# A change to a kernel

A Trainium2 kernel in Tile. Each change is traced through the code before it is run; then its result is given, and at the end why.

## The inputs

The reference program's inputs, by name, type and shape:

~~~text
x: float32 [4, 512, 256]
ctx_1024: float32 [4, 1024, 256]
mask_BxSxS2_bf1: bool [4, 512, 1024]
L0_xattn_w_sim: float32 [768]
L0_xattn_b_sim: float32 [1]
L0_xattn_W_qv: float32 [1024, 256]
L0_xattn_b_qv: float32 [256]
L0_ffn_gate_w: float32 [12, 256]
L0_ffn_expert_bias: float32 [12]
L0_ffn_w1: float32 [8, 512, 256]
L0_ffn_w2: float32 [8, 256, 512]
L1_xattn_Wq: float32 [256, 256]
L1_xattn_Wkv: float32 [256, 512]
L1_xattn_Wo: float32 [256, 256]
L1_ffn_Wg: float32 [256, 8]
L1_ffn_alpha: float32 [8]
L1_ffn_ln_w: float32 [8, 256]
L1_ffn_ln_b: float32 [8, 256]
L1_ffn_fc1_w: float32 [8, 256, 1024]
L1_ffn_fc1_b: float32 [8, 1024]
L1_ffn_fc2_w: float32 [8, 1024, 256]
L1_ffn_fc2_b: float32 [8, 256]
~~~

## The kernel

This version passes the check below.

~~~python
from contextlib import ExitStack
import concourse.bass as bass
import concourse.tile as tile
from concourse import mybir
from concourse.masks import make_identity, make_upper_triangular
from concourse._compat import with_exitstack
F32 = mybir.dt.float32
BF16 = mybir.dt.bfloat16
I32 = mybir.dt.int32
U8 = mybir.dt.uint8
AF = mybir.ActivationFunctionType
ALU = mybir.AluOpType
AX = mybir.AxisListType
PSUM = bass.MemoryType.PSUM
P = 128
NB = 4
S = 512
NT = S // P
M = 1024
NJ = M // P
D = 256
NC = D // P
NH = 4
HD = 64
EX = 8
ET0 = 12
FF0 = 512
FF1 = 1024
EPS = 1e-5
REGION = NB * S
ROW = D + 2
TILES = NB * S * 2 // P + EX - 1
RING = 3
W1ROW = NC * FF1 + 2 * NC + FF1 // P
ATT_SCALE = 0.125
MASKED = 3.0e38
LEAST = -1.0e38
TAKEN = -3.0e38
GROUPS = ((28, 32), (35, 37))
@with_exitstack
def two_layers(ctx: ExitStack, tc: tile.TileContext, io, out):
    nc = tc.nc
    const = ctx.enter_context(tc.tile_pool(name="const", bufs=1))
    res = ctx.enter_context(tc.tile_pool(name="res", bufs=1))
    k8 = ctx.enter_context(tc.tile_pool(name="k8", bufs=6))
    big = ctx.enter_context(tc.tile_pool(name="big", bufs=2))
    k4 = ctx.enter_context(tc.tile_pool(name="k4", bufs=12))
    sm = ctx.enter_context(tc.tile_pool(name="sm", bufs=4))
    ps_s = ctx.enter_context(tc.tile_pool(name="ps_s", bufs=2, space=PSUM))
    ps_t = ctx.enter_context(tc.tile_pool(name="ps_t", bufs=2, space=PSUM))
    ps_m = ctx.enter_context(tc.tile_pool(name="ps_m", bufs=2, space=PSUM))
    dram = ctx.enter_context(tc.tile_pool(name="dram", bufs=1, space=bass.MemoryType.DRAM))
    def t8(shape, name, dt=F32):
        return k8.tile(shape, dt, tag="k8", name=name)
    def t4(shape, name, dt=F32):
        return k4.tile(shape, dt, tag="k4", name=name)
    def tbig(name):
        return big.tile([P, NJ, S], F32, tag="big", name=name)
    def tsmall(shape, tag, dt=F32):
        return sm.tile(shape, dt, tag=tag, name=tag, bufs=2 if tag[:3] in ("rt_", "tp_", "tt_") else None)
    def score_ps(name):
        return ps_s.tile([P, 2, 512], F32, tag="s", name=name)
    def tr_ps(name):
        return ps_t.tile([P, 512], F32, tag="t", name=name)
    def mm_ps(name):
        return ps_m.tile([P, 512], F32, tag="m", name=name)
    ident = const.tile([P, P], F32, tag="ident", name="ident")
    make_identity(nc, ident)
    ones = const.tile([P, P], F32, tag="ones", name="ones")
    nc.gpsimd.memset(ones, 1.0)
    eps = const.tile([P, 1], F32, tag="eps", name="eps")
    nc.gpsimd.memset(eps, EPS)
    desc_i = const.tile([P, ET0], I32, tag="desc_i", name="desc_i")
    nc.gpsimd.iota(desc_i, [[-1, ET0]], base=ET0, channel_multiplier=0)
    desc = const.tile([P, ET0], F32, tag="desc", name="desc")
    nc.gpsimd.tensor_copy(desc, desc_i)
    before = const.tile([P, P], F32, tag="before", name="before")
    make_upper_triangular(nc, before, 1.0, diag=False)
    token_i = const.tile([P, NB * NT + 1], I32, tag="token_i", name="token_i")
    nc.gpsimd.iota(token_i, [[P, NB * NT + 1]], base=0, channel_multiplier=1)
    token = const.tile([P, NB * NT + 1], F32, tag="token", name="token")
    nc.gpsimd.tensor_copy(token, token_i)
    spare = token[:, NB * NT : NB * NT + 1]
    spare_neg = const.tile([P, 1], F32, tag="spare_neg", name="spare_neg")
    nc.gpsimd.tensor_scalar(spare_neg, spare, -1.0, None, ALU.mult)
    base_i = const.tile([P, ET0], I32, tag="base_i", name="base_i")
    nc.gpsimd.iota(base_i, [[REGION, ET0]], base=0, channel_multiplier=0)
    base = const.tile([P, ET0], F32, tag="base", name="base")
    nc.gpsimd.tensor_copy(base, base_i)
    tile_i = const.tile([P, TILES], I32, tag="tile_i", name="tile_i")
    nc.gpsimd.iota(tile_i, [[1, TILES]], base=0, channel_multiplier=0)
    tile_f = const.tile([P, TILES], F32, tag="tile_f", name="tile_f")
    nc.gpsimd.tensor_copy(tile_f, tile_i)
    rows = dram.tile([EX * REGION, ROW], F32, tag="rows", name="rows")
    acc = dram.tile([NB * S + P, D], F32, tag="acc", name="acc")
    ys = dram.tile([2 * NB * S, D], F32, tag="ys", name="ys")
    zeros = t4([P, ROW], "zeros")
    nc.gpsimd.memset(zeros, 0.0)
    nc.gpsimd.dma_start(out=acc[NB * S :, :], in_=zeros[:, 0:D])
    def after(a, b, why):
        info = mybir.DependencyInfo(mybir.DependencyClass.Sync, mybir.DependencyReason.DATA)
        tc.add_manual_dep(a.ins, b.ins.name, info, reason=why)
    def small(name, shape, src):
        t = const.tile(shape, F32, tag=name, name=name)
        nc.scalar.dma_start(out=t, in_=src)
        return t
    x = []
    ctxT = []
    ctxn = {}
    def load_ctxn(b):
        t = t8([P, NJ, D], f"ctxn_{b}")
        nc.sync.dma_start(out=t, in_=io["ctx"][b].rearrange("(j p) d -> p j d", p=P))
        ctxn[b] = t
    for b in range(NB):
        t = res.tile([P, NT, D], F32, tag=f"x{b}", name=f"x_{b}")
        nc.sync.dma_start(out=t, in_=io["x"][b].rearrange("(t p) d -> p t d", p=P))
        x.append(t)
        if b == 0:
            wsim = small("wsim", [P, 3, NC], io["w_sim"])
            bsim = small("bsim", [P, 1], io["b_sim"].partition_broadcast(P))
        t = res.tile([P, NC, M], F32, tag=f"ctxT{b}", name=f"ctxT_{b}")
        last_load = nc.sync.dma_start(out=t, in_=io["ctxT"][b].rearrange("(c p) m -> p c m", p=P))
        ctxT.append(t)
        if b == 0:
            load_ctxn(0)
            wqv = t8([P, 8, D], "wqv")
            nc.sync.dma_start(out=wqv, in_=io["W_qv"].rearrange("(k p) d -> p k d", p=P))
    bqv = small("bqv", [P, D], io["b_qv"].partition_broadcast(P))
    wsim_row = small("wsim_row", [P, D], io["w_sim_row"].partition_broadcast(P))
    gate_w = small("gate_w", [P, NC, ET0], io["gate_wT"].rearrange("(c p) e -> p c e", p=P))
    gate_b = small("gate_b", [ET0, 1], io["expert_bias"])
    wg = small("wg", [P, NC, EX], io["Wg"].rearrange("(c p) e -> p c e", p=P))
    alpha = small("alpha", [P, EX], io["alpha"].partition_broadcast(P))
    fc2b = small("fc2b", [EX, D], io["fc2_b"])
    wq = small("wq", [P, NC, D], io["Wq"].rearrange("(c p) n -> p c n", p=P))
    wkv = small("wkv", [P, NC, 2 * D], io["Wkv"].rearrange("(c p) n -> p c n", p=P))
    wo = small("wo", [P, NC, D], io["Wo"].rearrange("(c p) n -> p c n", p=P))
    fills = []
    for e in range(EX):
        i = nc.gpsimd.dma_start(
            out=rows[e * REGION : (e + 1) * REGION, :].rearrange("(p k) r -> p k r", p=P),
            in_=zeros.unsqueeze(1).to_broadcast([P, REGION // P, ROW]),
        )
        after(i, last_load, "the first loads go before")
        fills.append(i)
    ys_fill = nc.gpsimd.dma_start(
        out=ys[:, :].rearrange("(p k) d -> p k d", p=P),
        in_=zeros[:, 0:D].unsqueeze(1).to_broadcast([P, 2 * NB * S // P, D]),
    )
    after(ys_fill, last_load, "the first loads go before")
    def layernorm(src, name):
        st = tsmall([P, NT, 6], "ln_st")
        mv = tsmall([P, NT, 2], "ln_mv")
        for t in range(NT):
            nc.vector.bn_stats(out=st[:, t, :], in_=src[:, t, :])
            nc.vector.bn_aggr(out=mv[:, t, :], in_=st[:, t, :])
        sd = tsmall([P, NT], "ln_sd")
        nc.scalar.activation(sd, mv[:, :, 1], AF.Sqrt, bias=eps)
        rs = tsmall([P, NT], "ln_rs")
        nc.vector.reciprocal(rs, sd)
        dst = t4([P, NT, D], name)
        for t in range(NT):
            nc.vector.tensor_scalar(
                dst[:, t, :], src[:, t, :], mv[:, t, 0:1], rs[:, t : t + 1], ALU.subtract, ALU.mult
            )
        return dst
    def transposed(src, name):
        for c in range(NC):
            pt = tr_ps(f"{name}_{c}")
            for t in range(NT):
                nc.tensor.transpose(pt[:, bass.ts(t, P)], src[:, t, bass.ts(c, P)], ident)
            yield c, pt
    def to_sbuf(dst, src, name):
        for c, pt in transposed(src, name):
            if c % 2 == 0:
                nc.vector.tensor_copy(dst[:, c, :], pt)
            else:
                nc.scalar.copy(dst[:, c, :], pt)
        return dst
    def softmax_exp(dst, src, scale, negmax):
        tot = tsmall([P, 1], "sx_tot")
        nc.scalar.activation(dst, src, AF.Exp, bias=negmax, scale=scale, accum_out=tot)
        rt = tsmall([P, 1], "sx_rt")
        nc.vector.reciprocal(rt, tot)
        nc.vector.tensor_scalar(dst, dst, rt, None, ALU.mult)
    def turn_probs(dst, p, t, name):
        for g in range(2):
            pt = tr_ps(f"{name}_{g}")
            for j in range(4):
                nc.tensor.transpose(pt[:, bass.ts(j, P)], p[:, bass.ts(4 * g + j, P)], ident)
            d = dst[:, 4 * g : 4 * g + 4, bass.ts(t, P)]
            s = pt.rearrange("p (j n) -> p j n", n=P)
            if g == 0:
                nc.vector.tensor_copy(d, s)
            else:
                nc.scalar.copy(d, s)
    def sim_prep(b):
        xn = layernorm(x[b], f"xn0_{b}")
        eT = t4([P, NC, S], f"eT_{b}")
        qT = t4([P, NC, S], f"q0T_{b}")
        for c, pt in transposed(xn, f"eTp_{b}"):
            nc.vector.tensor_copy(eT[:, c, :], pt)
            nc.vector.tensor_scalar(
                qT[:, c, :], eT[:, c, :], wsim[:, 2, c : c + 1], wsim[:, 1, c : c + 1], ALU.mult, ALU.add
            )
        negmax = tsmall([P, NT], "s0_negmax")
        r = tsmall([P, NT], "s0_r")
        for t in range(NT):
            junk = t4([P, D], f"junk_{b}_{t}")
            nc.vector.tensor_tensor_reduce(
                junk, xn[:, t, :], wsim_row, 1.0, 0.0, ALU.mult, ALU.add, r[:, t : t + 1]
            )
        nc.gpsimd.tensor_tensor(x[b], x[b], bqv.unsqueeze(1).to_broadcast([P, NT, D]), ALU.add)
        return dict(b=b, xn=xn, eT=eT, qT=qT, negmax=negmax, r=r)
    def sim_scores(st, t):
        b = st["b"]
        sp = score_ps(f"s0_{b}_{t}")
        for c in range(NC):
            for h in range(2):
                nc.tensor.matmul(
                    sp[:, h, :], st["qT"][:, c, bass.ts(t, P)], ctxT[b][:, c, bass.ts(h, 512)],
                    start=(c == 0), stop=(c == NC - 1),
                )
        spf = sp.rearrange("p h n -> p (h n)")
        nm = st["negmax"][:, t : t + 1]
        nc.vector.tensor_reduce(nm, spf, AX.X, ALU.max, negate=True)
        p = t4([P, M], f"p0_{b}_{t}")
        softmax_exp(p, spf, 1.0, nm)
        return p
    def sim_finish(st):
        b, xn, eT, aT = st["b"], st["xn"], st["eT"], st["aT"]
        mx = tsmall([P, NT], "b0_mx")
        nc.vector.scalar_tensor_tensor(mx, st["r"], bsim, st["negmax"], ALU.add, ALU.subtract)
        m1 = tsmall([P, 1], "b0_m1")
        nc.vector.tensor_reduce(m1, mx, AX.X, ALU.max)
        gp = tr_ps(f"g0_{b}")
        nc.tensor.transpose(gp[0:1, 0:P], m1, ident)
        g = tsmall([1, 1], "b0_g")
        nc.vector.tensor_reduce(g, gp[0:1, 0:P], AX.X, ALU.max, negate=True)
        hq = t4([P, NC, S], f"hqT_{b}")
        eh = t4([P, NC, S], f"ehT_{b}")
        def attend(c):
            op = mm_ps(f"hq_{b}_{c}")
            for j in range(NJ):
                nc.tensor.matmul(
                    op, ctxn[b][:, j, bass.ts(c, P)], aT[:, j, :], start=(j == 0), stop=(j == NJ - 1)
                )
            nc.scalar.copy(hq[:, c, :], op)
            nc.vector.tensor_tensor(eh[:, c, :], op, eT[:, c, :], ALU.mult)
        attend(0)
        yield
        bp = tr_ps(f"gb0_{b}")
        nc.tensor.matmul(bp[:, 0:1], ones[0:1, :], g, start=True, stop=True)
        gb = tsmall([P, 1], "b0_gb")
        nc.vector.tensor_copy(gb, bp[:, 0:1])
        eb = tsmall([P, NT], "b0_eb")
        es = tsmall([P, 1], "b0_es")
        nc.scalar.activation(eb, mx, AF.Exp, bias=gb, accum_out=es)
        attend(1)
        yield
        hp = tr_ps(f"hc0_{b}")
        nc.tensor.matmul(hp[0:1, D : D + 1], es, ones[:, 0:1], start=True, stop=True)
        for t in range(NT):
            nc.tensor.matmul(
                hp[0:1, 0:D], eb[:, t : t + 1], xn[:, t, :], start=(t == 0), stop=(t == NT - 1)
            )
        rt = tsmall([1, 1], "b0_rt")
        nc.vector.reciprocal(rt, hp[0:1, D : D + 1])
        hr = sm.tile([1, D], F32, tag="b0_hr", name=f"b0_hr_{b}", bufs=1)
        nc.vector.tensor_scalar(hr, hp[0:1, 0:D], rt, None, ALU.mult)
        ops = {}
        def products(t, k, last):
            if not last:
                ops[t] = mm_ps(f"hcq_{b}_{t}")[:, 0:D]
            op = ops[t]
            for c in range(NC):
                for i, (l, w) in enumerate(k):
                    nc.tensor.matmul(
                        op, l[:, c, bass.ts(t, P)], w(c), start=(not last and c == 0 and i == 0),
                        stop=(last and c == NC - 1),
                    )
        late = [(hq, lambda c: wqv[:, 2 + c, :]), (eh, lambda c: wqv[:, 4 + c, :])]
        for t in range(2):
            products(t, late, False)
        yield
        hp = tr_ps(f"hcc0_{b}")
        for c in range(NC):
            nc.tensor.matmul(hp[:, c : c + 1], hr[:, bass.ts(c, P)], ones[0:1, 0:1], start=True, stop=True)
        hc = tsmall([P, NC], "b0_hc")
        nc.vector.tensor_copy(hc, hp[:, 0:NC])
        weff = sm.tile([P, NC, D], F32, tag="weff", name=f"weff_{b}", bufs=1)
        for c in range(NC):
            nc.vector.scalar_tensor_tensor(
                weff[:, c, :], wqv[:, 6 + c, :], hc[:, c : c + 1], wqv[:, c, :], ALU.mult, ALU.add
            )
        for t in range(NT):
            if t >= 2:
                products(t, late, False)
            products(t, [(eT, lambda c: weff[:, c, :])], True)
            nc.vector.tensor_tensor(x[b][:, t, :], ops[t], x[b][:, t, :], ALU.add)
        yield
    def layer0_attention():
        st, ps, routes = {0: sim_prep(0)}, {}, []
        def scores(b, t):
            ps[t] = sim_scores(st[b], t)
        def turns(b, t):
            if t == 0:
                st[b]["aT"] = tbig(f"a0T_{b}")
            turn_probs(st[b]["aT"], ps.pop(t), t, f"a0t_{b}_{t}")
        load_ctxn(1)
        scores(0, 0)
        scores(0, 1)
        turns(0, 0)
        scores(0, 2)
        turns(0, 1)
        scores(0, 3)
        st[1] = sim_prep(1)
        turns(0, 2)
        turns(0, 3)
        for b in range(NB):
            more = b + 1 < NB
            fin = sim_finish(st[b])
            next(fin)
            if more:
                scores(b + 1, 0)
            if routes:
                next(routes[-1])
            next(fin)
            if more:
                scores(b + 1, 1)
            next(fin)
            if more:
                turns(b + 1, 0)
            next(fin)
            r = route_steps(L0, b)
            routes.append(r)
            next(r)
            if more:
                scores(b + 1, 2)
                turns(b + 1, 1)
                scores(b + 1, 3)
                if b + 2 < NB:
                    load_ctxn(b + 2)
                    st[b + 2] = sim_prep(b + 2)
                turns(b + 1, 2)
                next(r)
                next(r)
                turns(b + 1, 3)
                next(r)
        return r
    def ctx_room(k, shape, name):
        return res.tile(shape, F32, tag=f"ctxT{k}", name=name)
    def mha_kv(b):
        kT = ctx_room(0, [P, NC, M], "kT_2") if b == 2 else t8([P, NC, M], f"kT_{b}")
        for n in range(NC):
            for h in range(2):
                op = mm_ps(f"k_{b}_{n}_{h}")
                for c in range(NC):
                    nc.tensor.matmul(
                        op, wkv[:, c, bass.ts(n, P)], ctxT[b][:, c, bass.ts(h, 512)],
                        start=(c == 0), stop=(c == NC - 1),
                    )
                if h == 0:
                    nc.scalar.copy(kT[:, n, bass.ts(h, 512)], op)
                else:
                    nc.vector.tensor_copy(kT[:, n, bass.ts(h, 512)], op)
        v = ctx_room(1, [P, NJ, D], "v_2") if b == 2 else t8([P, NJ, D], f"v_{b}")
        for g in range(NJ // 2):
            op = mm_ps(f"v_{b}_{g}")
            for k in range(2):
                for c in range(NC):
                    nc.tensor.matmul(
                        op[:, bass.ts(k, D)], ctxT[b][:, c, bass.ts(2 * g + k, P)], wkv[:, c, D : 2 * D],
                        start=(c == 0), stop=(c == NC - 1),
                    )
            d = v[:, 2 * g : 2 * g + 2, :].rearrange("p j n -> p (j n)")
            if g % 2 == 0:
                nc.vector.tensor_copy(d, op)
            else:
                nc.scalar.copy(d, op)
        return dict(b=b, kT=kT, v=v)
    def mha_q(st):
        b = st["b"]
        mask = t4([P, NT, M], f"mask_{b}", U8)
        nc.gpsimd.dma_start(out=mask, in_=io["mask"][b].rearrange("(t p) m -> p t m", p=P))
        xn = layernorm(x[b], f"xn2_{b}")
        yield
        xT = to_sbuf(t4([P, NC, S], f"xn2T_{b}"), xn, f"xn2Tp_{b}")
        yield
        qT = t4([P, NC, S], f"q2T_{b}")
        for n in range(NC):
            op = mm_ps(f"q_{b}_{n}")
            for c in range(NC):
                nc.tensor.matmul(
                    op, wq[:, c, bass.ts(n, P)], xT[:, c, :], start=(c == 0), stop=(c == NC - 1)
                )
            if n == 0:
                nc.vector.tensor_copy(qT[:, n, :], op)
            else:
                nc.scalar.copy(qT[:, n, :], op)
        st.update(qT=qT, mask=mask)
        yield
    def mha_scores(st, n, t):
        b = st["b"]
        if n == 0:
            if t == 0:
                st["mbias"] = t8([P, NT, M], f"mbias_{b}", BF16)
            nc.vector.tensor_scalar(
                st["mbias"][:, t, :], st["mask"][:, t, :], 1.0, MASKED, ALU.subtract, ALU.mult
            )
        sps = [score_ps(f"s2_{b}_{n}_{t}_{r}") for r in range(2)]
        for k in range(2):
            for r in range(2):
                at = slice(r * HD, r * HD + HD)
                nc.tensor.matmul(
                    sps[r][:, k, :], st["qT"][at, n, bass.ts(t, P)], st["kT"][at, n, bass.ts(k, 512)],
                    start=True, stop=True,
                )
        ps = []
        tot = sm.tile([P, 2], F32, tag="s2_tot", name=f"s2_tot_{b}_{n}_{t}", bufs=6)
        for r in range(2):
            p = t4([P, M], f"p2_{b}_{n}_{t}_{r}")
            nm = tsmall([P, 1], "s2_nm")
            nc.vector.tensor_tensor_reduce(
                p, sps[r].rearrange("p h n -> p (h n)"), st["mbias"][:, t, :],
                -ATT_SCALE, -ATT_SCALE * LEAST, ALU.add, ALU.min, nm,
            )
            nc.scalar.activation(p, p, AF.Exp, bias=nm, scale=-1.0, accum_out=tot[:, r : r + 1])
            ps.append(p)
        nc.vector.reciprocal(tot, tot)
        return ps, tot
    def mha_turn(aT, p, name, ev):
        for g in range(2):
            pt = tr_ps(f"{name}_{g}")
            for j in range(4):
                nc.tensor.transpose(pt[:, bass.ts(j, P)], p[:, bass.ts(4 * g + j, P)], ident)
            d = aT[:, 512 * g : 512 * g + 512]
            if ev + g == 0:
                nc.vector.tensor_copy(d, pt)
            else:
                nc.scalar.copy(d, pt)
    def mha_turns(st, n, t, ps):
        b = st["b"]
        aT = tbig(f"a2T_{b}_{n}_{t}").rearrange("p (r k) s -> p r (k s)", r=2)
        for r, p in enumerate(ps):
            yield aT
            mha_turn(aT[:, r, :], p, f"a2t_{b}_{n}_{t}_{r}", r)
        yield
    def mha_values(st, n, t, aT, tot):
        b = st["b"]
        op2 = mm_ps(f"o_{b}_{n}_{t}")
        op = op2[:, 0:P]
        rs = sm.tile([P, 2, HD], F32, tag="s2_rs", name=f"s2_rs_{b}_{n}_{t}", bufs=3)
        nc.gpsimd.tensor_copy(rs, tot.unsqueeze(2).to_broadcast([P, 2, HD]))
        for j in range(NJ):
            for r in range(2):
                nc.tensor.matmul(
                    op[r * HD : r * HD + HD, :], st["v"][:, j, bass.ts(2 * n + r, HD)], aT[:, r, bass.ts(j, P)],
                    start=(j == 0), stop=(j == NJ - 1),
                )
        if n == 0:
            st["oT"] = sm.tile([P, NC, P], F32, tag="oT", name=f"oT_{b}_{t}", bufs=1)
        nc.tensor.transpose(op2[:, P : 2 * P], rs.rearrange("p r h -> p (r h)"), ident)
        rT = sm.tile([P, P], F32, tag="s2_rT", name=f"s2_rT_{b}_{n}_{t}", bufs=2)
        nc.scalar.copy(rT, op2[:, P : 2 * P])
        nc.vector.tensor_tensor(st["oT"][:, n, :], op, rT, ALU.mult)
    def mha_out(st, t):
        b = st["b"]
        op = mm_ps(f"wo_{b}_{t}")[:, 0:D]
        for c in range(NC):
            nc.tensor.matmul(op, st["oT"][:, c, :], wo[:, c, :], start=(c == 0), stop=(c == NC - 1))
        nc.vector.tensor_tensor(x[b][:, t, :], op, x[b][:, t, :], ALU.add)
    def layer1_attention(sts):
        units = []
        for _ in mha_q(sts[0]):
            pass
        for b in range(NB):
            units += [(b, t, n) for t in range(NT) for n in range(NC)]
        ps, aTs = {}, {}
        route, queries = None, None
        for i in range(len(units) + 4):
            if i < len(units):
                b, t, n = units[i]
                ps[i] = mha_scores(sts[b], n, t)
            if 0 <= i - 2 < len(units):
                b, t, n = units[i - 2]
                turns = mha_turns(sts[b], n, t, ps[i - 2][0])
                aTs[i - 2] = next(turns)
                next(turns)
            if 0 <= i - 4 < len(units):
                b, t, n = units[i - 4]
                if n == NC - 1:
                    mha_out(sts[b], t)
            if 0 <= i - 3 < len(units):
                b, t, n = units[i - 3]
                mha_values(sts[b], n, t, aTs.pop(i - 3), ps.pop(i - 3)[1])
            if route:
                next(route, None)
            if queries:
                next(queries, None)
            if 0 <= i - 2 < len(units):
                next(turns)
            b = i // (2 * NT) + 1
            if b < NB and i % (2 * NT) == 2:
                queries = mha_q(sts[b] if b in sts else sts.setdefault(b, mha_kv(b)))
                next(queries)
            b, k = divmod(i - 11, 2 * NT)
            if k == 0 and 0 <= b < NB:
                route = route_steps(L1, b)
                next(route)
        for _ in route:
            pass
    def top2(lg, ne, pick):
        shape = [P, NT, ne]
        by_e = desc[:, ET0 - ne :].unsqueeze(1).to_broadcast(shape)
        def over(v):
            return v.unsqueeze(2).to_broadcast(shape)
        m = []
        l = lg
        for k in range(2):
            mk = tsmall([P, NT], f"tp_m{k}")
            nc.vector.tensor_reduce(mk, l, AX.X, ALU.max)
            o = pick[:, k]
            nc.vector.tensor_tensor(o, l, over(mk), ALU.is_equal)
            nc.vector.tensor_tensor(o, o, by_e, ALU.mult)
            at = tsmall([P, NT], f"tp_at{k}")
            nc.vector.tensor_reduce(at, o, AX.X, ALU.max)
            nc.vector.tensor_tensor(o, o, over(at), ALU.is_equal)
            m.append(mk)
            if k == 0:
                l = tsmall(shape, "tp_l")
                nc.vector.scalar_tensor_tensor(l, o, TAKEN, lg, ALU.mult, ALU.add)
        d = tsmall([P, NT], "tp_d")
        nc.vector.tensor_tensor(d, m[1], m[0], ALU.subtract)
        e = tsmall([P, NT], "tp_e")
        nc.scalar.activation(e, d, AF.Exp)
        den = tsmall([P, NT], "tp_den")
        nc.vector.tensor_scalar(den, e, 1.0, None, ALU.add)
        w = tsmall([P, 2, NT], "tp_w")
        nc.vector.reciprocal(w[:, 0], den)
        nc.vector.tensor_tensor(w[:, 1], e, w[:, 0], ALU.mult)
        return w
    class Layer:
        def __init__(self, n, ne, nf, w, bias):
            self.n, self.ne, self.nf, self.w, self.bias = n, ne, nf, w, bias
            self.run = []
            self.state = {}
    L0 = Layer(0, ET0, FF0 // P, gate_w, gate_b)
    L1 = Layer(1, EX, FF1 // P, wg, None)
    scatters, row_loads, y_stores = [], [], []
    def route_norm(L, b):
        st = tsmall([P, NT, 6], "ln_st")
        mv = tsmall([P, NT, 2], "ln_mv")
        for t in range(NT):
            nc.vector.bn_stats(out=st[:, t, :], in_=x[b][:, t, :])
            nc.vector.bn_aggr(out=mv[:, t, :], in_=st[:, t, :])
        sd = tsmall([P, NT], "ln_sd")
        nc.scalar.activation(sd, mv[:, :, 1], AF.Sqrt, bias=eps)
        rs = tsmall([P, NT], "ln_rs")
        nc.vector.reciprocal(rs, sd)
        buf = t8([P, 2, NT, ROW], f"rowbuf{L.n}_{b}")
        if L.n == 0:
            xn = buf[:, 0, :, 0:D]
        else:
            xn = t4([P, NT, D], f"xn3_{b}")
            v2 = tsmall([P, NT], "rt_v2")
            nc.vector.tensor_tensor(v2, mv[:, :, 1], rs, ALU.mult)
            nc.vector.tensor_tensor(v2, v2, rs, ALU.mult)
            sd2 = tsmall([P, NT], "rt_sd2")
            nc.scalar.activation(sd2, v2, AF.Sqrt, bias=eps)
            rz = tsmall([P, NT], "rt_rz")
            nc.vector.reciprocal(rz, sd2)
        for t in range(NT):
            nc.vector.tensor_scalar(
                xn[:, t, :], x[b][:, t, :], mv[:, t, 0:1], rs[:, t : t + 1], ALU.subtract, ALU.mult
            )
        for k in range(2):
            for t in range(NT):
                if L.n == 1:
                    nc.gpsimd.tensor_scalar(buf[:, k, t, 0:D], xn[:, t, :], rz[:, t : t + 1], None, ALU.mult)
                elif k == 1:
                    nc.gpsimd.tensor_copy(buf[:, 1, t, 0:D], xn[:, t, :])
            at = token[:, b * NT : (b + 1) * NT]
            if L.n == 0 and k == 1:
                nc.gpsimd.tensor_scalar(buf[:, k, :, D], at, float(NB * S), None, ALU.add)
            else:
                nc.gpsimd.tensor_copy(buf[:, k, :, D], at)
        L.state[b] = dict(xn=xn, buf=buf)
    def route_steps(L, b):
        ne = L.ne
        route_norm(L, b)
        yield
        if L.n == 1:
            yield
        xT = to_sbuf(t4([P, NC, S], f"xn{L.n}rT_{b}"), L.state[b]["xn"], f"xn{L.n}rTp_{b}")
        yield
        lt_ps = mm_ps(f"lgT{L.n}_{b}")[0:ne, :]
        for c in range(NC):
            nc.tensor.matmul(lt_ps, L.w[:, c, :], xT[:, c, :], start=(c == 0), stop=(c == NC - 1))
        lt = t4([ET0, S], f"lgTs{L.n}_{b}")[0:ne, :]
        if L.bias is not None:
            nc.vector.tensor_scalar(lt, lt_ps, L.bias, None, ALU.add)
        else:
            nc.vector.tensor_copy(lt, lt_ps)
        yield
        lgp = mm_ps(f"lg{L.n}_{b}")[:, 0 : NT * ne].rearrange("p (t e) -> p t e", e=ne)
        for t in range(NT):
            nc.tensor.transpose(lgp[:, t, :], lt[:, bass.ts(t, P)], ident[0:ne, 0:ne])
        lg = tsmall([P, NT, ne], "rt_lg")
        nc.vector.tensor_copy(lg, lgp)
        st = L.state.pop(b)
        buf, xn = st["buf"], st["xn"]
        shape = [P, 2, NT, ne]
        pick = tsmall(shape, "rt_pick")
        w = top2(lg, ne, pick)
        cnt = tsmall([P, NT, ne], "rt_cnt")
        nc.vector.tensor_tensor(cnt, pick[:, 0], pick[:, 1], ALU.add)
        yield
        if L.n == 1:
            yield
        pp = mm_ps(f"pos{L.n}_{b}")
        at_ps = pp[:, 0 : NT * ne].rearrange("p (t e) -> p t e", e=ne)
        tot = pp[:, NT * ne : 2 * NT * ne].rearrange("p (t e) -> p t e", e=ne)
        nc.tensor.matmul(at_ps, before, cnt, start=True, stop=True)
        nc.tensor.matmul(tot, ones, cnt, start=True, stop=True)
        r = const.tile([P, NT + 1, ne], F32, tag=f"run{L.n}{b}", name=f"run{L.n}_{b}")
        nc.vector.tensor_copy(r[:, 0, :], L.run[b - 1] if b else base[:, 0:ne])
        for t in range(NT):
            nc.vector.tensor_tensor(r[:, t + 1, :], tot[:, t, :], r[:, t, :], ALU.add)
        L.run.append(r[:, NT, :])
        at = tsmall([P, NT, ne], "rt_atp")
        nc.vector.tensor_tensor(at, at_ps, r[:, 0:NT, :], ALU.add)
        tmp = tsmall(shape, "rt_tmp")
        nc.vector.tensor_tensor(tmp, pick, at.unsqueeze(1).to_broadcast(shape), ALU.mult)
        pos = tsmall([P, 2, NT], "rt_pos")
        nc.vector.tensor_reduce(pos, tmp, AX.X, ALU.add)
        pos_i = tsmall([P, 2, NT], "rt_posi", I32)
        nc.vector.tensor_copy(pos_i, pos)
        wk = tsmall([P, 2, NT], "rt_wk")
        if L.n == 0:
            nc.vector.tensor_copy(buf[:, :, :, D + 1], w)
            nc.vector.tensor_reduce(wk, pick[:, :, :, EX:], AX.X, ALU.add)
            nc.vector.tensor_tensor(wk, wk, w, ALU.mult)
            wz = tsmall([P, NT], "rt_wz")
            nc.vector.tensor_tensor(wz, wk[:, 0], wk[:, 1], ALU.add)
        else:
            al = alpha.unsqueeze(1).unsqueeze(1).to_broadcast(shape)
            tmp2 = tsmall(shape, "rt_tmp2")
            nc.vector.tensor_tensor(tmp2, pick, al, ALU.mult)
            nc.vector.tensor_reduce(wk, tmp2, AX.X, ALU.add)
            nc.vector.tensor_tensor(wk, wk, w, ALU.mult)
            nc.vector.tensor_copy(buf[:, :, :, D + 1], wk)
        for k in range(2):
            for t in range(NT):
                i = nc.gpsimd.indirect_dma_start(
                    out=rows[:, :],
                    out_offset=bass.IndirectOffsetOnAxis(ap=pos_i[:, k, t : t + 1], axis=0),
                    in_=buf[:, k, t, :], in_offset=None,
                    bounds_check=EX * REGION - 1, oob_is_err=False,
                )
                if scatters:
                    tc.declare_no_dep(i.ins, group="rows", reason="no two tokens have the same row")
                for f in fills + row_loads:
                    after(i, f, "the rows are filled, and those of the other layer read, before")
                tc.add_to_no_dep_group("rows", i.ins)
                scatters.append(i)
        if L.n == 0:
            for t in range(NT):
                xs = x[b][:, t, :]
                nc.vector.scalar_tensor_tensor(xs, xn[:, t, :], wz[:, t : t + 1], xs, ALU.mult, ALU.add)
            yield
            return
        nc.vector.tensor_tensor(pick, pick, wk.unsqueeze(3).to_broadcast(shape), ALU.mult)
        comb = tsmall([P, NT, EX], "rt_comb")
        nc.vector.tensor_tensor(comb, pick[:, 0], pick[:, 1], ALU.add)
        yield
        cp = tr_ps(f"cT_{b}")
        for k in range(NT):
            nc.tensor.transpose(cp[0:EX, bass.ts(k, P)], comb[:, k, :], ident)
        cT = t4([EX, S], f"combT_{b}")
        nc.scalar.copy(cT, cp[0:EX, :])
        yield
        for k in range(0, NT, 2):
            op = mm_ps(f"b2_{b}_{k}")
            for j in range(2):
                nc.tensor.matmul(
                    op[:, bass.ts(j, D)], cT[:, bass.ts(k + j, P)], fc2b, start=True, stop=True
                )
            xs = x[b][:, k : k + 2, :]
            nc.vector.tensor_tensor(xs, op.rearrange("p (j d) -> p j d", d=D), xs, ALU.add)
        nc.sync.dma_start(out=acc[b * S : (b + 1) * S, :].rearrange("(t p) d -> p t d", p=P), in_=x[b])
        yield
    def tile_table(L):
        lim = L.run[NB - 1][:, 0:EX]
        big_shape = [P, TILES, EX]
        n = tsmall([P, EX], "tt_n")
        nc.vector.tensor_tensor(n, lim, base[:, 0:EX], ALU.subtract)
        nc.vector.tensor_scalar(n, n, float(P - 1), None, ALU.add)
        n_i = tsmall([P, EX], "tt_ni", I32)
        nc.vector.tensor_copy(n_i, n)
        nc.vector.tensor_scalar(n_i, n_i, 7, None, ALU.logical_shift_right)
        nt = tsmall([P, EX], "tt_nt")
        nc.vector.tensor_copy(nt, n_i)
        c = tsmall([P, EX], "tt_c")
        nc.vector.tensor_copy(c[:, 0:1], nt[:, 0:1])
        for e in range(1, EX):
            nc.vector.tensor_tensor(c[:, e : e + 1], c[:, e - 1 : e], nt[:, e : e + 1], ALU.add)
        past = t4(big_shape, f"tt_past{L.n}")
        nc.vector.tensor_tensor(
            past, c.unsqueeze(1).to_broadcast(big_shape), tile_f.unsqueeze(2).to_broadcast(big_shape), ALU.is_le
        )
        ef = const.tile([P, TILES], F32, tag="tt_ef", name=f"tt_ef{L.n}")
        nc.vector.tensor_reduce(ef, past, AX.X, ALU.add)
        nc.vector.tensor_scalar(ef, ef, float(EX - 1), None, ALU.min)
        step = tsmall([P, EX], "tt_step")
        nc.vector.tensor_scalar(step, nt, float(-P), float(REGION), ALU.mult, ALU.add)
        tmp = t4(big_shape, f"tt_tmp{L.n}")
        nc.vector.tensor_tensor(tmp, past, step.unsqueeze(1).to_broadcast(big_shape), ALU.mult)
        off = const.tile([P, TILES], F32, tag="tt_off", name=f"tt_off{L.n}")
        nc.vector.tensor_reduce(off, tmp, AX.X, ALU.add)
        nc.vector.scalar_tensor_tensor(off, tile_f, float(P), off, ALU.mult, ALU.add)
        tab = const.tile([P, 3, TILES], I32, tag="tab", name=f"tab{L.n}")
        nc.vector.tensor_copy(tab[:, 0, :], ef)
        nc.vector.tensor_scalar(tab[:, 1, :], off, float(EX * REGION - P), None, ALU.min)
        nc.vector.tensor_scalar(tab[:, 2, 0:RING], ef[:, 0:RING], 0.0, None, ALU.not_equal)
        nc.vector.tensor_tensor(tab[:, 2, RING:], ef[:, RING:], ef[:, 0 : TILES - RING], ALU.not_equal)
        dl = tsmall([P, EX], "tt_dl")
        nc.vector.tensor_tensor(dl[:, 0 : EX - 1], lim[:, 1:], lim[:, 0 : EX - 1], ALU.subtract)
        nc.vector.tensor_scalar(dl[:, EX - 1 :], lim[:, EX - 1 :], -1.0, None, ALU.mult)
        nc.vector.tensor_tensor(tmp, past, dl.unsqueeze(1).to_broadcast(big_shape), ALU.mult)
        left = const.tile([P, TILES], F32, tag="tt_left", name=f"tt_left{L.n}")
        nc.vector.tensor_reduce(left, tmp, AX.X, ALU.add)
        nc.vector.tensor_tensor(left, left, off, ALU.subtract)
        nc.vector.tensor_scalar(left, left, lim[:, 0:1], None, ALU.add)
        valid = const.tile([P, TILES], F32, tag="tt_valid", name=f"tt_valid{L.n}")
        nc.vector.tensor_scalar(valid, left, token[:, 0:1], None, ALU.is_gt)
        aside = const.tile([P, TILES], F32, tag="tt_aside", name=f"tt_aside{L.n}")
        if L.n == 0:
            past_ys = float(2 * NB * S)
            nc.vector.tensor_scalar(aside, valid, -past_ys, past_ys, ALU.mult, ALU.add)
        else:
            nc.vector.tensor_scalar(aside, valid, spare_neg, spare, ALU.mult, ALU.add)
        total = const.tile([1, 1], I32, tag="tt_total", name=f"tt_total{L.n}")
        nc.vector.tensor_copy(total, c[0:1, EX - 1 :])
        return tab, valid, aside, total
    def ring_slots(L):
        slots = []
        if L.n == 0:
            for s in range(RING):
                if s % 2 == 0:
                    t = tbig(f"w0s_{s}").rearrange("p (h w) n -> p h (w n)", w=2)
                h = 2 * (s % 2)
                slots.append((t[:, h, :], t[:, h + 1, :]))
        else:
            for s in range(RING):
                w1 = res.tile([P, W1ROW], F32, tag=f"ctxT{s}", name=f"w1s_{s}")
                w2 = t8([P, FF1 // P * D], f"w2s_{s}")
                slots.append((w1, w2))
        for s in range(RING):
            for part in range(2):
                ring_load(L, slots[s], part, slice(0, 1))
        return slots
    def ring_load(L, slot, part, e, **kw):
        src = io[f"w{part + 1}p{L.n}"][e].rearrange("a p f -> p (a f)")
        nc.sync.dma_start(out=slot[part], in_=src, **kw)
    def moe(L, slots):
        nf, n = L.nf, L.n
        ff = nf * P
        tab, valid, aside, total = tile_table(L)
        rts, tos, hTs, aTs, regs = {}, {}, {}, {}, {}
        def reg(k, i, hi):
            return nc.values_load(
                tab[0:1, k, i : i + 1], engines=[mybir.EngineType.SP], min_val=0, max_val=hi,
                skip_runtime_bounds_check_because="the table is clamped to this range where it is made",
            )
        def load_rows(i):
            rt = t4([P, ROW], f"row{n}_{i}")
            ld = nc.sync.dma_start(out=rt, in_=rows[bass.ds(reg(1, i, EX * REGION - P), P), :])
            for sc in scatters:
                after(ld, sc, "a tile's rows come from any of them")
            row_loads.append(ld)
            rts[i] = rt
        def load_w(i, part):
            if part == 0:
                regs[i] = (reg(0, i, EX - 1), reg(2, i, 1))
            e, chg = regs[i]
            ring_load(L, slots[i % RING], part, bass.ds(e, 1), cond=chg, bounds_check="skip_entire_dma")
        def turn(i):
            w1 = slots[i % RING][0]
            to = sm.tile([P, 1], I32, tag="to", name=f"to{n}_{i}", bufs=6)
            nc.vector.scalar_tensor_tensor(
                to, rts[i][:, D : D + 1], valid[:, i : i + 1], aside[:, i : i + 1], ALU.mult, ALU.add
            )
            tos[i] = to
            pt = tr_ps(f"ht{n}_{i}")
            hT = t4([P, NC, P], f"hT{n}_{i}")
            for c in range(NC):
                nc.tensor.transpose(pt[:, bass.ts(c, P)], rts[i][:, bass.ts(c, P)], ident)
            if n == 0:
                nc.vector.tensor_copy(hT.rearrange("p c n -> p (c n)"), pt[:, 0:D])
            else:
                for c in range(NC):
                    at = NC * ff + c
                    nc.vector.tensor_scalar(
                        hT[:, c, :], pt[:, bass.ts(c, P)], w1[:, at : at + 1], w1[:, at + NC : at + NC + 1],
                        ALU.mult, ALU.add,
                    )
            hTs[i] = hT
        def up(i):
            w1 = slots[i % RING][0]
            hT = hTs.pop(i)
            hp = score_ps(f"hp{n}_{i}")
            aT = t4([P, nf, P], f"aT{n}_{i}") if n == 0 else tbig(f"aT{n}_{i}")[:, :, 0:P]
            for f in range(nf):
                o = hp[:, f // 4, bass.ts(f % 4, P)]
                for c in range(NC):
                    nc.tensor.matmul(
                        o, w1[:, c * ff + f * P : c * ff + f * P + P], hT[:, c, :],
                        start=(c == 0), stop=(c == NC - 1),
                    )
            if n == 0:
                nc.scalar.activation(aT.rearrange("p f n -> p (f n)"), hp[:, 0, :], AF.Silu)
            else:
                for f in range(nf):
                    at = NC * ff + 2 * NC + f
                    nc.scalar.activation(
                        aT[:, f, :], hp[:, f // 4, bass.ts(f % 4, P)], AF.Gelu_apprx_tanh, bias=w1[:, at : at + 1]
                    )
            aTs[i] = aT
        def down(i):
            w2 = slots[i % RING][1]
            aT = aTs.pop(i)
            rt = rts.pop(i)
            to = tos.pop(i)
            op = mm_ps(f"y{n}_{i}")[:, 0:D]
            for f in range(nf):
                nc.tensor.matmul(
                    op, aT[:, f, :], w2[:, f * D : f * D + D], start=(f == 0), stop=(f == nf - 1)
                )
            y = t4([P, D], f"yw{n}_{i}")
            nc.vector.tensor_scalar(y, op, rt[:, D + 1 : D + 2], None, ALU.mult)
            where = bass.IndirectOffsetOnAxis(ap=to[:, 0:1], axis=0)
            if n == 0:
                st = nc.gpsimd.indirect_dma_start(
                    out=ys[:, :], out_offset=where, in_=y, in_offset=None,
                    bounds_check=2 * NB * S - 1, oob_is_err=False,
                )
                if y_stores:
                    tc.declare_no_dep(st.ins, group="ys", reason="no two tiles have the same row")
                    after(st, ys_fill, "the rows are filled before")
                tc.add_to_no_dep_group("ys", st.ins)
                y_stores.append(st)
            else:
                nc.gpsimd.indirect_dma_start(
                    out=acc[:, :], out_offset=where, in_=y, in_offset=None,
                    bounds_check=NB * S + P - 1, oob_is_err=True, compute_op=ALU.add,
                )
        def run(lo, hi, at=None):
            for i in range(lo, min(lo + 2, hi)):
                load_rows(i)
            for i in range(lo, min(lo + RING, hi)):
                for part in range(2):
                    load_w(i, part)
            turn(lo)
            for i in range(lo, hi + 1):
                if i < hi:
                    if i + 2 < hi:
                        load_rows(i + 2)
                    up(i)
                    if i + RING < hi:
                        load_w(i + RING, 0)
                    if i + 1 < hi:
                        turn(i + 1)
                if i > lo:
                    down(i - 1)
                    if i - 1 + RING < hi:
                        load_w(i - 1 + RING, 1)
                if i == at:
                    used.append(
                        nc.values_load(
                            total[0:1, 0:1], engines=None, min_val=0, max_val=TILES,
                            skip_runtime_bounds_check_because="at most TILES: one tile of each expert is not full",
                        )
                    )
        def rest(k):
            if k == len(GROUPS[n]):
                return
            lo = GROUPS[n][k]
            with tc.If(used[0] > lo):
                run(lo, GROUPS[n][k + 1] if k + 1 < len(GROUPS[n]) else TILES)
                rest(k + 1)
        used = []
        run(0, GROUPS[n][0], 8)
        rest(0)
    def layer0_experts(route):
        slots = ring_slots(L0)
        sts = {0: mha_kv(0)}
        for _ in route:
            pass
        sts[1] = mha_kv(1)
        moe(L0, slots)
        sts[2] = mha_kv(2)
        for b in range(NB):
            y = t8([P, 2, NT, D], f"yb_{b}")
            for k in range(2):
                at = (k * NB + b) * S
                ld = nc.sync.dma_start(out=y[:, k], in_=ys[at : at + S, :].rearrange("(t p) d -> p t d", p=P))
                for i in y_stores:
                    after(ld, i, "a token's rows come from any of them")
            for k in range(2):
                nc.vector.tensor_tensor(x[b], y[:, k], x[b], ALU.add)
        return sts
    def layer1_experts():
        moe(L1, ring_slots(L1))
        nc.sync.dma_start(
            out=out.rearrange("b s d -> (b s) d").rearrange("(q r) d -> q (r d)", q=16),
            in_=acc[0 : NB * S, :].rearrange("(q r) d -> q (r d)", q=16),
        )
    with tc.manual_schedule(engines={mybir.EngineType.PE}):
        route = layer0_attention()
        with tc.manual_schedule(engines={mybir.EngineType.SP}):
            sts = layer0_experts(route)
        layer1_attention(sts)
        with tc.manual_schedule(engines={mybir.EngineType.SP}):
            layer1_experts()
def _layouts(i):
    import numpy as np
    def a(name):
        return np.asarray(i[name])
    def cols(v):
        v = v.reshape(*v.shape[:-1], v.shape[-1] // P, P)
        return np.moveaxis(v, -1, 0)
    def chunks(v):
        e, r, n = v.shape
        return v.reshape(e, r // P, P, n).transpose(0, 2, 1, 3).reshape(e, P, r // P * n)
    ctx = a("ctx_1024")
    return {
        "x": a("x"),
        "ctx": ctx,
        "ctxT": ctx.transpose(0, 2, 1),
        "mask": a("mask_BxSxS2_bf1").view(np.uint8),
        "w_sim": cols(a("L0_xattn_w_sim").reshape(3, D)),
        "b_sim": a("L0_xattn_b_sim"),
        "W_qv": a("L0_xattn_W_qv"),
        "b_qv": a("L0_xattn_b_qv"),
        "w_sim_row": a("L0_xattn_w_sim")[0:D],
        "gate_wT": a("L0_ffn_gate_w").T,
        "expert_bias": a("L0_ffn_expert_bias").reshape(ET0, 1),
        "w1p0": chunks(a("L0_ffn_w1").transpose(0, 2, 1)),
        "w2p0": chunks(a("L0_ffn_w2").transpose(0, 2, 1)),
        "Wq": a("L1_xattn_Wq"),
        "Wkv": a("L1_xattn_Wkv"),
        "Wo": a("L1_xattn_Wo"),
        "Wg": a("L1_ffn_Wg"),
        "alpha": a("L1_ffn_alpha"),
        "w1p1": np.concatenate(
            [
                chunks(a("L1_ffn_fc1_w")),
                chunks(a("L1_ffn_ln_w")[:, :, None]),
                chunks(a("L1_ffn_ln_b")[:, :, None]),
                chunks(a("L1_ffn_fc1_b")[:, :, None]),
            ],
            axis=2,
        ),
        "w2p1": chunks(a("L1_ffn_fc2_w")),
        "fc2_b": a("L1_ffn_fc2_b"),
    }
def kernel(**inputs):
    import numpy as np
    import concourse.bacc as bacc
    from concourse.bass_utils import run_bass_kernel_spmd
    nc = bacc.Bacc("TRN2", target_bir_lowering=False, num_devices=1)
    arrays, io = {}, {}
    for name, v in _layouts(inputs).items():
        v = np.ascontiguousarray(v)
        arrays[f"in_{name}"] = v
        io[name] = nc.dram_tensor(f"in_{name}", v.shape, mybir.dt.from_np(v.dtype), kind="ExternalInput").ap()
    out = nc.dram_tensor("out", (NB, S, D), F32, kind="ExternalOutput").ap()
    with tile.TileContext(nc) as tc:
        two_layers(tc, io, out)
    r = run_bass_kernel_spmd(nc, [arrays], core_ids=[0])
    return r.results[0]["out"]
~~~

## The check

Each version is built for the chip and then run in the instruction-level simulator with its race detector on. The run must end, and the outputs must be finite and agree with the reference within bounds. A version can fail by a data race, a semaphore race, a deadlock, NaN or inf, wrong values, a read of memory that it has not written, or a refusal by the build. The simulator fills memory that was never written with NaN and refuses most reads of bytes that still belong to an earlier tile. Tile gives a tile its slot at its first write; tiles of one tag take their slots in the order in which the code first writes them, while other ready work may be reordered; a deadlock over slots is found when the kernel is built.

## Change 1, to the kernel above

~~~diff
--- before.py
+++ after.py
@@ -194,8 +194,10 @@
                 nc.vector.tensor_copy(d, s)
             else:
                 nc.scalar.copy(d, s)
-    def sim_prep(b):
-        xn = layernorm(x[b], f"xn0_{b}")
+    def sim_norm(b):
+        return dict(b=b, xn=layernorm(x[b], f"xn0_{b}"))
+    def sim_prep(st):
+        b, xn = st["b"], st["xn"]
         eT = t4([P, NC, S], f"eT_{b}")
         qT = t4([P, NC, S], f"q0T_{b}")
         for c, pt in transposed(xn, f"eTp_{b}"):
@@ -203,15 +205,17 @@
             nc.vector.tensor_scalar(
                 qT[:, c, :], eT[:, c, :], wsim[:, 2, c : c + 1], wsim[:, 1, c : c + 1], ALU.mult, ALU.add
             )
-        negmax = tsmall([P, NT], "s0_negmax")
+        nc.gpsimd.tensor_tensor(x[b], x[b], bqv.unsqueeze(1).to_broadcast([P, NT, D]), ALU.add)
+        st.update(eT=eT, qT=qT, negmax=tsmall([P, NT], "s0_negmax"))
+    def sim_rows(st):
+        b, xn = st["b"], st["xn"]
         r = tsmall([P, NT], "s0_r")
         for t in range(NT):
             junk = t4([P, D], f"junk_{b}_{t}")
             nc.vector.tensor_tensor_reduce(
                 junk, xn[:, t, :], wsim_row, 1.0, 0.0, ALU.mult, ALU.add, r[:, t : t + 1]
             )
-        nc.gpsimd.tensor_tensor(x[b], x[b], bqv.unsqueeze(1).to_broadcast([P, NT, D]), ALU.add)
-        return dict(b=b, xn=xn, eT=eT, qT=qT, negmax=negmax, r=r)
+        st["r"] = r
     def sim_scores(st, t):
         b = st["b"]
         sp = score_ps(f"s0_{b}_{t}")
@@ -300,54 +304,63 @@
             nc.vector.tensor_tensor(x[b][:, t, :], ops[t], x[b][:, t, :], ALU.add)
         yield
     def layer0_attention():
-        st, ps, routes = {0: sim_prep(0)}, {}, []
+        st, ps = {0: sim_norm(0)}, {}
         def scores(b, t):
             ps[t] = sim_scores(st[b], t)
         def turns(b, t):
             if t == 0:
                 st[b]["aT"] = tbig(f"a0T_{b}")
             turn_probs(st[b]["aT"], ps.pop(t), t, f"a0t_{b}_{t}")
+        def step():
+            if route is not None:
+                next(route)
+        sim_prep(st[0])
+        st[1] = sim_norm(1)
         load_ctxn(1)
         scores(0, 0)
         scores(0, 1)
+        sim_rows(st[0])
         turns(0, 0)
         scores(0, 2)
         turns(0, 1)
         scores(0, 3)
-        st[1] = sim_prep(1)
+        sim_prep(st[1])
         turns(0, 2)
         turns(0, 3)
+        route = None
         for b in range(NB):
             more = b + 1 < NB
             fin = sim_finish(st[b])
             next(fin)
+            if b + 2 < NB:
+                st[b + 2] = sim_norm(b + 2)
+            step()
             if more:
                 scores(b + 1, 0)
-            if routes:
-                next(routes[-1])
             next(fin)
+            step()
             if more:
                 scores(b + 1, 1)
             next(fin)
             if more:
                 turns(b + 1, 0)
             next(fin)
-            r = route_steps(L0, b)
-            routes.append(r)
-            next(r)
+            step()
             if more:
+                sim_rows(st[b + 1])
                 scores(b + 1, 2)
                 turns(b + 1, 1)
                 scores(b + 1, 3)
                 if b + 2 < NB:
                     load_ctxn(b + 2)
-                    st[b + 2] = sim_prep(b + 2)
+                    sim_prep(st[b + 2])
+            step()
+            if more:
                 turns(b + 1, 2)
-                next(r)
-                next(r)
                 turns(b + 1, 3)
-                next(r)
-        return r
+            route = route_steps(L0, b)
+            next(route)
+        return route
     def ctx_room(k, shape, name):
         return res.tile(shape, F32, tag=f"ctxT{k}", name=name)
     def mha_kv(b):
~~~

### Trace

1. The hunks, in order.
 - `sim_prep` splits: `sim_norm(b)` makes `xn` (k4, `ln_*` tags); `sim_prep(st)` takes `xn` and makes `eT`, `qT` (k4).
 - The `bqv` add on `x[b]` and the `s0_negmax` tile stay in `sim_prep`; the four `junk` reductions into `s0_r` move to `sim_rows(st)`, stored as `st["r"]`.
 - `layer0_attention`: `sim_norm(1)` moves before the first scores; `sim_norm(b + 2)` goes after the first `next(fin)`; a single `route` is driven by `step()`, four calls per trip, and the new route starts at the trip's end. Tags touched: k4 (12), k8 (6), big (2), PSUM `s`, `t`, `m` (2 each), and the small tags.

2. Names and keys. Does each stage find its dictionary entries? `sim_scores` reads `st["qT"]`, `st["negmax"]`; `sim_finish` reads `xn, eT, aT, r, negmax`. For b=0: `sim_norm(0)`, `sim_prep(st[0])`, scores, `sim_rows(st[0])`, then finish. For b=1: norm and prep before the loop, `sim_rows(st[1])` in trip 0 before `sim_finish(st[1])` in trip 1. For b=2: norm in trip 0, prep in trip 0 after `scores(1, 3)`, `scores(2, 0)` in trip 1, rows in trip 1. For b=3: norm and prep in trip 1, rows in trip 2. Each key is set before its read. `step` reads `route` as a closure cell, first called after `route = None`.

3. Generator counts. `route_steps` for L0 yields after norm (1), `to_sbuf` (2), logits (3), top2 (4), scatter and residual (5). At the end of trip b comes yield 1; trip b+1 has `step()` after fin 1, fin 2, fin 4 and after the `sim_prep` block, giving yields 2, 3, 4, 5. No sixth `next` falls on a spent generator, because `route` is replaced straight after the fifth. Trip 0 steps do nothing. Trip 3 takes route 2 through 5 and leaves route 3 at yield 1, and `layer0_experts` drains it with `for _ in route`, as its caller needs. `sim_finish` has four yields and is advanced four times. `L.run[b - 1]` is appended in yield 5, before route b can reach its own.

4. Values in `x[b]`. Could the bias enter the normalisation? `layernorm` reads `x[b]` in `sim_norm`; the Pool add comes later in code, in `sim_prep`, so Tile records the write after those reads. Could route statistics see an incomplete x? `route_norm` now runs at the end of trip b, after fin 4 writes every `x[b][:, t, :]`. Step 5 of route b then adds `xn * wz` to `x[b]` in trip b+1, whose other work touches only x[b+1] and x[b+3]. The sums are unchanged.
 `r` needs `xn` only, and `wsim_row` is loaded beforehand; the moved reduction is the same expression.

5. k4, 12 slots: do longer `xn` and route lives fill it? Counting in code order, with `zeros` freed by fills that depend only on earlier loads.
 Before the loop: xn0, eT0, qT0, xn1 = 4; p00, p01 = 6; one junk at a time = 7 by life. `turns(0, 0)` drops one, `scores(0, 2)` adds one. After `scores(0, 3)`, qT0 is dead: xn0, eT0, xn1, p02, p03, then eT1, qT1 = 7; after the turns 5.
 Trip 0: hq0, eh0 = 7, xn2 = 8, p10 = 9, p11 = 10; fin 3 ends xn0, `turns(1, 0)` ends p10.
 Even if `zeros` still sat there, 11.
 Trip 1: xn1, eT1, xn2, eT2, qT2 = 5; hq1, eh1 = 7; xn3 = 8; step 2 writes xn0rT_0 = 9; p20 = 10; step 3 reads xn0rT in matmuls and then writes lgTs, so 11 for a moment at most by life, 10 after; p21 = 11. Then fin 3 ends xn1 and `turns(2, 0)` ends p20 = 9. fin 4 ends eT1, hq1, eh1; step 4 ends lgTs.

6. The rest of that peak. After step 4 of trip 1: xn2, eT2, qT2, xn3, p21 = 5; junk, p22, p23 pass, and eT3, qT3 bring it to 7 or 8.
 Trip 2 has no `sim_norm(4)`: xn2, eT2, xn3, eT3, qT3, hq2, eh2, a route tile, p30, p31 = 10. Trip 3 holds xn3, eT3, hq3, eh3 and a route tile. The greatest is 11 of 12, so each first write has a slot freed by earlier code; with PE held to program order, running in code order is a legal completion.

7. PSUM `m`, two slots. fin 3 leaves `hcq_b_0` and `hcq_b_1` open until fin 4: does a moved step request a third in between? Between those two `next(fin)` calls stands only `turns(b + 1, 0)`, which uses tag `t`. Step 3 (`lgT`) runs after fin 2, when both `hq` tiles have been read; step 4 (`lg`) after fin 4; step 5 (`pos`) later. In fin 4, t=2 asks for a slot after t=0 has been added into x. No third holder appears.
 Tag `t`: step 2's two tiles are copied out within the step, and gp, bp, hp are all read before their own stage yields, `hp` through `hr`. Tag `s`: each score tile is read by the reduction and the exponential in the same call.
 The accumulation groups across fin 3 and fin 4 stay alone in their banks, so no foreign start clears their written-bits; the Trainium skill's PSUM page says such a clear covers the whole bank in the written quadrants.

8. k8, 6 slots. Order: ctxn_0, wqv, ctxn_1, ctxn_2, rowbuf0_0, ctxn_3, rowbuf0_1 and so on. In trip 1 the live ones are wqv, ctxn_1 until attend(1), ctxn_2, rowbuf0_0, ctxn_3: 5 at most. rowbuf0_0 ends with the step 5 scatter and residual before rowbuf0_1 is written. Going into the experts: rowbuf0_3, kT_0, v_0, then route 3 is drained before kT_1. That fits.
 big: a0T_b dies at attend(1), a0T_{b+1} begins at `turns(b + 1, 0)`; two slots serve.

9. Small tags. `ln_*` have four and end within one norm; the interleaved route norms use them in turn. `s0_negmax` and `s0_r` overlap for two batches at most, out of 4. `rt_*` and `tp_*` have two, and only one route is ever between steps 4 and 5. `weff` and `b0_hr` with one slot stay inside a single `sim_finish`.

10. Ordering and legality. Scatters keep their explicit edges to `fills`, and declared no-dep applies to disjoint rows, in the same sequence of batches. No operand form, shape or engine is new; Pool touches only SBUF (`x`, `bqv`), consistent with the Trainium skill's rule that GpSimd has no PSUM access.

11. Weighing. No place above ends in a fault. The riskiest new life is the early `sim_norm(b + 2)` together with the spread route, which raises k4 to 11 of 12 in trip 1 at `scores(2, 1)`; it closes because `xn0rT` is last read by the matmuls before `lgTs` is written, and fin 3 frees xn1 next. The forecast is a pass, with slot pressure as the remaining doubt.

Verdict before the run: it passes the check (chance of passing: 90 in 100).

### Result

The version passed the check.

## Why change 1 passed

A near version deadlocked:

~~~text
DeadlockException: Deadlock detected!
Tile lg0_0_738 (needed by I-739, InstMatmult from kernel.py::621) is waiting for a slot of tag 'm' of pool 'ps_m' (bufs=2); all of that tag's slots are held by hcq_1_0_728, hcq_1_1_733.
If the tiles on a line above must be live at the same time, raise bufs= for their tag or give some of them another tag.
  line 992, in kernel: with tile.TileContext(nc) as tc:
~~~

From that version to this one:

~~~diff
--- before.py
+++ after.py
@@ -343,8 +343,8 @@
                 scores(b + 1, 1)
             next(fin)
-            step()
             if more:
                 turns(b + 1, 0)
             next(fin)
+            step()
             if more:
                 sim_rows(st[b + 1])
~~~

The change spreads a route's stages between the stages of `sim_finish`, and tag `m` has `bufs=2`. Stage three of `sim_finish` runs `products(t, late, False)` for `range(2)`, which opens `hcq_b_0` and `hcq_b_1`. Both stay open until stage four calls `products(..., True)` and adds `ops[t]` into `x[b]`. No `mm_ps` tile may be first written on PE between those two `next(fin)` calls.

In this version only `turns(b + 1, 0)` stands there, and it uses tag `t`. The step that makes `lg0_0` is the third `step()` of trip 1, placed after the fourth `next(fin)`, when both tiles have been added into x.

The near version put that `step()` directly after the third `next(fin)`. Its message names exactly this: `lg0_0` waits for a slot of `m`, held by `hcq_1_0` and `hcq_1_1`. PE runs under `tc.manual_schedule`, so the transposes into `lg0_0` precede the closing `hcq` matmuls, which alone lead to a free slot: a cycle. The two versions differ only in that line.

The rule comes from the message (the slots and their holders) and the code (`bufs=2`, PE order). The near version yields no program, so nothing of it reaches a chip; this version on a chip is not run.

The trace in hindsight. Step 7 decided it: it names `hcq_b_0` and `hcq_b_1` as open from fin 3 to fin 4, finds only `turns(b + 1, 0)` between, and places step 4 (`lg`) after fin 4. The near version's message confirms that this is the live hazard. Recounted: four `step()` calls take a route from yield 1 to 5; tag `k4` peaks at 11 of 12 at `scores(2, 1)`. Step 11 gives the k4 pressure first rank, while the near version broke on `m`; the pass settles its remaining doubt over slots for the build. No step rests on left-out lines.

To carry over. When generator stages are moved between the stages of another on an engine in program order, list the PSUM tiles left open at each yield and check that no stage placed there first writes a tile of the same tag when all its slots are held.
